# Uniform three-duo cadence for the one-hot row picks, and a later count-copy / page-move schedule on the scalar engine in the edge sweep

A Trainium2 kernel in raw Bass, reviewed for correctness before it was run.

## The reference

~~~python
import numpy as np
import jax
import jax.numpy as jnp
def _softmax(x, axis=-1):
    return jax.nn.softmax(x, axis=axis)
def _gelu(x):
    return jax.nn.gelu(x, approximate=True)
def _silu(x):
    return jax.nn.silu(x)
def _sigmoid(x):
    return jax.nn.sigmoid(x)
def _layernorm(x, axis=-1, eps=1e-05):
    m = jnp.mean(x, axis=axis, keepdims=True)
    v = jnp.var(x, axis=axis, keepdims=True)
    return (x - m) / jnp.sqrt(v + eps)
def _scatter_add(tgt, idx, src, axis=0):
    return tgt.at[idx].add(src)
def _segment_sum(src, seg, n):
    return jax.ops.segment_sum(src, seg, n)
kernel_name = 'mk_gnn_resnorm_d4_gnn_r32_c984d5'
def setup_inputs(seed: int=0):
    np.random.seed(seed)
    _w = jnp.asarray
    def _rec_inputs():
        import jax
        import jax.numpy as jnp
        _gk = jax.random.key(seed)
        x = -0.0009044 + 1 * jax.random.normal(jax.random.fold_in(_gk, 1), (3125, 32), jnp.float32)
        src = jax.random.randint(jax.random.fold_in(_gk, 2), (100000,), 0, 3125, jnp.int32)
        dst = jax.random.randint(jax.random.fold_in(_gk, 3), (100000,), 0, 3125, jnp.int32)
        _o = jnp.argsort(dst, stable=True)
        src = src[_o]
        dst = dst[_o]
        edge_type_86 = jax.random.randint(jax.random.fold_in(_gk, 13), (100000,), 0, 86, jnp.int32)
        return (x, src, dst, edge_type_86)
    x, src, dst, edge_type_86 = _rec_inputs()
    def _L0_gnn_setup():
        import jax, jax.numpy as jnp
        import numpy as np
        N_NODES = 50000
        N_EDGES = 25000
        INP_DIM = 32
        OUT_DIM = 32
        ATTN_DIM = 32
        NUM_RELS = 86
        NUM_BASES = 16
        GAMMA = 0.0
        key = jax.random.key(seed)
        ks = jax.random.split(key, 12)
        return {'h': jax.random.normal(ks[0], (N_NODES, INP_DIM), jnp.float32), 'weight': jax.random.normal(ks[1], (NUM_BASES, INP_DIM, OUT_DIM), jnp.float32), 'w_comp': jax.random.normal(ks[2], (NUM_RELS, NUM_BASES), jnp.float32), 'self_loop_weight': jax.random.normal(ks[3], (INP_DIM, OUT_DIM), jnp.float32), 'A1_w': jax.random.normal(ks[4], (ATTN_DIM, INP_DIM), jnp.float32), 'A1_b': jax.random.normal(ks[5], (ATTN_DIM,), jnp.float32), 'A2_w': jax.random.normal(ks[6], (ATTN_DIM, INP_DIM), jnp.float32), 'A2_b': jax.random.normal(ks[7], (ATTN_DIM,), jnp.float32), 'rel_emb': jax.random.normal(ks[8], (NUM_RELS, ATTN_DIM), jnp.float32), 'src': jax.random.randint(ks[9], (N_EDGES,), 0, N_NODES, jnp.int32), 'dst': jax.random.randint(ks[10], (N_EDGES,), 0, N_NODES, jnp.int32), 'etype': jax.random.randint(ks[11], (N_EDGES,), 0, NUM_RELS, jnp.int32)}
    _L0_gnn_all = _L0_gnn_setup()
    _L0_gnn_in = {k: v for k, v in _L0_gnn_all.items() if k in ('weight', 'w_comp', 'self_loop_weight', 'A1_w', 'A1_b', 'A2_w', 'A2_b', 'rel_emb')}
    del _L0_gnn_all
    def _L1_gnn_setup():
        import jax, jax.numpy as jnp
        import numpy as np
        N_NODES = 50000
        N_EDGES = 50000
        D_FEAT = 32
        key = jax.random.key(seed)
        kx, ke = jax.random.split(key)
        x = jax.random.normal(kx, (N_NODES, D_FEAT), dtype=jnp.float32)
        edge_index = jax.random.randint(ke, (2, N_EDGES), 0, N_NODES, dtype=jnp.int64)
        return {'x': x, 'edge_index': edge_index, 'num_nodes': N_NODES}
    _L1_gnn_all = _L1_gnn_setup()
    _L1_gnn_in = {k: v for k, v in _L1_gnn_all.items() if k in ()}
    del _L1_gnn_all
    def _L2_gnn_setup():
        import jax, jax.numpy as jnp
        import numpy as np
        N_NODES = 3125
        N_EDGES = 50000
        DIM1 = 32
        LEAKY_SLOPE = 0.01
        key = jax.random.key(seed)
        k1, k2, k3, k4 = jax.random.split(key, 4)
        h = jax.random.normal(k1, (N_NODES, DIM1), dtype=jnp.float32)
        attn_w = jax.random.normal(k2, (2 * DIM1,), dtype=jnp.float32) * (1.0 / np.sqrt(2 * DIM1))
        src = jax.random.randint(k3, (N_EDGES,), 0, N_NODES, dtype=jnp.int32)
        dst = jax.random.randint(k4, (N_EDGES,), 0, N_NODES, dtype=jnp.int32)
        return {'h': h, 'attn_w': attn_w, 'src': src, 'dst': dst}
    _L2_gnn_all = _L2_gnn_setup()
    _L2_gnn_in = {k: v for k, v in _L2_gnn_all.items() if k in ('attn_w',)}
    del _L2_gnn_all
    def _L3_gnn_setup():
        import jax, jax.numpy as jnp
        import numpy as np
        N_NODES = 3125
        N_EDGES = 50000
        D_FEAT = 32
        K = 10
        ALPHA = 0.1
        key = jax.random.key(seed)
        k1, k2, k3 = jax.random.split(key, 3)
        feat = jax.random.normal(k1, (N_NODES, D_FEAT), dtype=jnp.float32)
        src = jax.random.randint(k2, (N_EDGES,), 0, N_NODES, dtype=jnp.int64)
        dst = jax.random.randint(k3, (N_EDGES,), 0, N_NODES, dtype=jnp.int64)
        return {'feat': feat, 'src': src, 'dst': dst}
    _L3_gnn_all = _L3_gnn_setup()
    _L3_gnn_in = {k: v for k, v in _L3_gnn_all.items() if k in ()}
    del _L3_gnn_all
    return {'x': x, 'src': src, 'dst': dst, 'edge_type_86': edge_type_86, 'L0_gnn_weight': _L0_gnn_in['weight'], 'L0_gnn_w_comp': _L0_gnn_in['w_comp'], 'L0_gnn_self_loop_weight': _L0_gnn_in['self_loop_weight'], 'L0_gnn_A1_w': _L0_gnn_in['A1_w'], 'L0_gnn_A1_b': _L0_gnn_in['A1_b'], 'L0_gnn_A2_w': _L0_gnn_in['A2_w'], 'L0_gnn_A2_b': _L0_gnn_in['A2_b'], 'L0_gnn_rel_emb': _L0_gnn_in['rel_emb'], 'L2_gnn_attn_w': _L2_gnn_in['attn_w']}
def reference(x, src, dst, edge_type_86, L0_gnn_weight, L0_gnn_w_comp, L0_gnn_self_loop_weight, L0_gnn_A1_w, L0_gnn_A1_b, L0_gnn_A2_w, L0_gnn_A2_b, L0_gnn_rel_emb, L2_gnn_attn_w):
    import jax
    import jax.numpy as jnp
    def _L0_gnn_ref(h, weight, w_comp, self_loop_weight, A1_w, A1_b, A2_w, A2_b, rel_emb, src, dst, etype):
        import jax, jax.numpy as jnp
        import numpy as np
        N_NODES = 50000
        N_EDGES = 25000
        INP_DIM = 32
        OUT_DIM = 32
        ATTN_DIM = 32
        NUM_RELS = 86
        NUM_BASES = 16
        GAMMA = 0.0
        E = src.shape[0]
        N = h.shape[0]
        x = h[src]
        y = h[dst]
        c = w_comp[etype]
        xb = jnp.einsum('ei,bio->ebo', x, weight)
        msg = jnp.einsum('eb,ebo->eo', c, xb)
        x_hat = x @ A1_w.T + A1_b
        y_hat = y @ A2_w.T + A2_b + rel_emb[etype]
        scale = jnp.sqrt(jnp.asarray(INP_DIM, h.dtype))
        a = jnp.tanh(jax.nn.relu(jnp.sum(x_hat * y_hat, axis=-1) / scale))
        a = jnp.where(a > GAMMA, a, jnp.zeros_like(a))
        nei = jax.ops.segment_sum(a[:, None] * msg, dst, num_segments=N)
        last_e = jax.ops.segment_max(jnp.arange(E, dtype=jnp.int32), dst, num_segments=N)
        last_e = jnp.clip(last_e, 0, E - 1)
        curr = h[src[last_e]] @ self_loop_weight
        in_deg = jax.ops.segment_sum(jnp.ones((E,), h.dtype), dst, num_segments=N)
        h_new = jnp.where((in_deg > 0)[:, None], nei + curr, jnp.zeros_like(nei))
        return jax.nn.relu(h_new)
    def _L1_gnn_ref(x, edge_index, num_nodes):
        import jax, jax.numpy as jnp
        import numpy as np
        N_NODES = 50000
        N_EDGES = 50000
        D_FEAT = 32
        src = edge_index[0]
        dst = edge_index[1]
        msgs = x[src]
        out = jax.ops.segment_sum(msgs, dst, num_segments=num_nodes)
        return out
    def _L2_gnn_ref(h, attn_w, src, dst):
        import jax, jax.numpy as jnp
        import numpy as np
        N_NODES = 3125
        N_EDGES = 50000
        DIM1 = 32
        LEAKY_SLOPE = 0.01
        N, d = h.shape
        s_src = h @ attn_w[:d]
        s_dst = h @ attn_w[d:]
        e = s_src[src] + s_dst[dst]
        e = jnp.where(e >= 0, e, LEAKY_SLOPE * e)
        m = jax.ops.segment_max(e, dst, num_segments=N)
        ex = jnp.exp(e - m[dst])
        denom = jax.ops.segment_sum(ex, dst, num_segments=N)
        alpha = ex / denom[dst]
        out = jax.ops.segment_sum(h[src] * alpha[:, None], dst, num_segments=N)
        return out
    def _L3_gnn_ref(feat, src, dst):
        import jax, jax.numpy as jnp
        import numpy as np
        N_NODES = 3125
        N_EDGES = 50000
        D_FEAT = 32
        K = 10
        ALPHA = 0.1
        n = feat.shape[0]
        ones = jnp.ones(src.shape[0], dtype=feat.dtype)
        out_deg = jax.ops.segment_sum(ones, src, num_segments=n)
        in_deg = jax.ops.segment_sum(ones, dst, num_segments=n)
        src_norm = jnp.clip(out_deg, 1.0, None) ** (-0.5)
        dst_norm = jnp.clip(in_deg, 1.0, None) ** (-0.5)
        feat0 = feat
        def step(f, _):
            f = f * src_norm[:, None]
            agg = jax.ops.segment_sum(f[src], dst, num_segments=n)
            f = agg * dst_norm[:, None]
            f = (1.0 - ALPHA) * f + ALPHA * feat0
            return (f, None)
        feat, _ = jax.lax.scan(step, feat, None, length=K)
        return feat
    edge_index = jnp.stack([src, dst])
    x = _layernorm(x + _L0_gnn_ref(x, L0_gnn_weight, L0_gnn_w_comp, L0_gnn_self_loop_weight, L0_gnn_A1_w, L0_gnn_A1_b, L0_gnn_A2_w, L0_gnn_A2_b, L0_gnn_rel_emb, src, dst, edge_type_86), axis=-1)
    x = _layernorm(x + _L1_gnn_ref(x, edge_index, 3125), axis=-1)
    x = _layernorm(x + _L2_gnn_ref(x, L2_gnn_attn_w, src, dst), axis=-1)
    x = _layernorm(x + _L3_gnn_ref(x, src, dst), axis=-1)
    return x
_drawn_inputs = setup_inputs
def setup_inputs(seed=0):
    import zlib
    import numpy as np
    out = dict(_drawn_inputs(seed))
    spreads = {}
    factors = {}
    for name, (base, spread) in spreads.items():
        noise = np.random.default_rng([zlib.crc32(name.encode()), seed]).standard_normal(out[name].shape)
        drawn = base * np.exp(spread * noise) if base else spread * noise
        out[name] = jnp.asarray(drawn.astype(out[name].dtype))
    for name, factor in factors.items():
        out[name] = (out[name] * factor).astype(out[name].dtype)
    return out
~~~

## The kernel before

This version passed the check below.

Parts that the change does not touch are left out, as marked.

~~~python
from contextlib import ExitStack
from math import sqrt
import concourse.bass as bass
from concourse import mybir
F32, I32 = mybir.dt.float32, mybir.dt.int32
I8, BF16, F16, FP8, U8 = mybir.dt.int8, mybir.dt.bfloat16, mybir.dt.float16, mybir.dt.float8e4, mybir.dt.uint8
ALU, ACT, AX = mybir.AluOpType, mybir.ActivationFunctionType, mybir.AxisListType
P = 128
NODES, FEAT = 3125, 32
BLOCKS = -(-NODES // P)
NODES_PAD = BLOCKS * P
EDGES = 100000
TILES = -(-EDGES // P)
RELS, BASES = 86, 16
ROW = 64
BANK = 512
CHUNKS = [(c, min(BANK, NODES - c)) for c in range(0, NODES, BANK)]
PER_BANK = BANK // ROW
STEPS, ALPHA = 10, 0.1
SLOPE, EPS = 0.01, 1e-5
FAR = 1e30
REL_ROW = FEAT + FEAT * FEAT
EDGE_COLS = 4
EDGES_PAD = TILES * P
SLOTS = 4
GROUPS = -(-TILES // SLOTS)
WINDOW = SLOTS * P
GROUPED = GROUPS * WINDOW
PAGE = 20
STARTS = (0, 1, 5, 9)
WIDTH = 11
HOTS = WIDTH + 1
PAIR_DSTS = (8, WIDTH, WIDTH, HOTS)
PAIRS = PAGE * BLOCKS
DUO = 2
DUOS = GROUPS // DUO
WIDE = DUO * SLOTS
LINE = 4
LINES = GROUPS // LINE
LINE_DUOS = LINE // DUO
LINE_BUFS = 3
BATCH = 4
BATCHES = GROUPS // BATCH
BATCH_DUOS = BATCH // DUO
AHEAD = 11
SIDES = 14
PAGES = 5
DELAY = 2
ROW_PAGES = 6
STORE_DELAY = SIDES + 10
LINE_ROWS = 98
LINE_GROUPS = GROUPS // LINE_ROWS
NOWHERE = NODES_PAD - 1
PICK_WIDE = 4
PICK_DEEP = -(-BLOCKS // PICK_WIDE)
PICK_RING = 4
PICK_SCALE = 128.0
PICK_LIMIT = 500.0
PICK_UNITS = ((2, 2, 2, 1), (3, 2, 2))
def pick_plan():
    starts, units, picked, at = [], {}, [], 1
    while at + len(PICK_UNITS[len(picked) % 2]) + 1 < DUOS:
        c, deep = len(picked), 0
        for d, n in enumerate(PICK_UNITS[c % 2]):
            units[at + d] = [(c, j) for j in range(deep, deep + n)]
            deep += n
        assert deep == PICK_DEEP
        starts.append(at)
        at += len(PICK_UNITS[c % 2])
        picked.append(at + 1)
    return starts, units, picked
PICK_STARTS, UNITS_AT, PICKED = pick_plan()
PICKS = len(PICKED)
PICK_READ_AT = {d - 1: c for c, d in enumerate(PICKED)}
CODES_AT = {c if c < 2 else DUO * PICK_STARTS[c - 1] + SIDES: c for c in range(PICKS)}
assert len(CODES_AT) == PICKS
PICK_TURN = sum(len(units) for units in PICK_UNITS)
PICK_SETS = [(n, len(PICK_UNITS), PICK_TURN) for n in range(len(PICK_UNITS))]
FIRST_STORED = 5
FIRST_SIDES = FIRST_STORED * P // PAGE - 1
MIXES = BASES + 1
QUARTERS = P // FEAT
PER_QUARTER = BASES // QUARTERS
MIX_COLS = PER_QUARTER + 1
assert QUARTERS * PER_QUARTER == BASES
SCORED = FEAT + 1
REL_COLS = SCORED + BASES
SIDE = RELS + PAGE
PROJ = 2 * FEAT + SCORED
PROJ_AT, PROJ_PER_BANK = 100, 5
assert LINES * LINE == GROUPS == BATCHES * BATCH and PAIRS <= BANK and LINE_ROWS * LINE_GROUPS == GROUPS
assert DUOS * DUO == GROUPS and LINE_DUOS * DUO == LINE and BATCH_DUOS * DUO == BATCH == LINE and PICKED[-1] < DUOS
ADJ_COLS = BLOCKS * P
ADJ_MAX = 8
PARTS = 2 * FEAT + 1
PART_SCALE = 128.0
SET = 4
SETS = -(-BLOCKS // SET)
SUM_AT = 72
SOFT = FEAT + 1
SOFT_SCALE = 8192.0
SOFT_PER_BANK = 7
MASKS = 4
BY_SCALAR = range(2, BLOCKS, 3)
ALL_BUT_LOWEST = -16843010
ALL_LEAD = 6
DEGREES_BEFORE = (1, 3, 15, 25)
PIECE, PIECES = 1024, 2
SRC_NORM_MAX, DST_NORM_MAX = 0.945, 100.0
SUM_BANKS = 8 - SET
EARLY = 5 * SET
def final_after(cols):
    return GROUPS - 2 - (NODES - PAGE - cols) // PAGE
P_REL, P_SUM, P_MAX, P_SOFT, P_OUTDEG, P_PROP = range(6)
ROWS_GATHERED = {P_REL: 3, P_SUM: 1, P_MAX: 2, P_SOFT: 2, P_OUTDEG: 0, P_PROP: 1}
SUM_COLS = {P_REL: FEAT, P_SUM: FEAT + 1, P_SOFT: FEAT + 1, P_OUTDEG: 1, P_PROP: FEAT}
def rows_of(b):
    return min(P, NODES - b * P)
class Chain:
    def __init__(self, eng, sem):
        self.eng, self.sem, self.count, self.loops = eng, sem, 0, []
    def value(self):
        total = self.count
        for var, per_turn, _, _ in self.loops:
            total = var * per_turn + total
        return total
    def link(self, instruction):
        self.step(instruction)
        self.wait()
    def step(self, instruction):
        instruction.then_inc(self.sem, 1)
        self.count += 1
    def wait(self):
        self.eng.wait_ge(self.sem, self.value())
    def enter(self, var, turns, per_turn):
        self.loops.append((var, per_turn, turns, self.count))
    def leave(self):
        _, per_turn, turns, start = self.loops.pop()
        assert self.count - start == per_turn, (self.count - start, per_turn)
        self.count = start + turns * per_turn
class Carver:
    def __init__(self, whole, words):
        self.whole, self.words, self.at = whole, words, 0
    def cut(self, cols, dt=F32, n=P, n0=0):
        size = {F32: 4, I32: 4, BF16: 2, F16: 2, FP8: 1, U8: 1}[dt]
        words = -(-cols * size // 4)
        ap = self.whole[n0:n0 + n, self.at:self.at + words]
        self.at += words
        assert self.at <= self.words, (self.at, self.words)
        return (ap if dt == F32 else ap.bitcast(dt))[:, 0:cols]
def gnn(nc, x_pad, edges, src_cols, pick_rows, dst_cols, next_cols, bases, dst_rows_in, rel_rows_in, a1_rows, a2_rows, rel_emb_cols,
         weight, w_comp, w_comp_t, self_loop, a1_t, a2_t, rel_emb, attn_w, out):
    ctx = ExitStack()
    with ctx:
        def sb(name, shape, dt=F32):
            return ctx.enter_context(nc.sbuf_tensor(name, shape, dt))
        def sem(name):
            return ctx.enter_context(nc.semaphore(name))
        feat_table = nc.dram_tensor("feat_table", [NODES_PAD, ROW], F32, kind="Internal").ap()
        dst_table = nc.dram_tensor("dst_table", [NODES_PAD, FEAT], F32, kind="Internal").ap()
        dst_parts = nc.dram_tensor("dst_parts", [NODES_PAD, 3 * REL_COLS], BF16, kind="Internal").ap()
        agg_table = nc.dram_tensor("agg_table", [NODES_PAD, FEAT], F32, kind="Internal").ap()
        line_table = nc.dram_tensor("line_table", [2, GROUPED], BF16, kind="Internal").ap()
        pick_table = nc.dram_tensor("pick_table", [PICKS, DUO * WINDOW], F16, kind="Internal").ap()
        rel_table = nc.dram_tensor("rel_table", [RELS, REL_ROW], F32, kind="Internal").ap()
        x = sb("x", [P, BLOCKS, FEAT])
        rows = sb("rows", [P, BLOCKS, ROW])
        dst_rows = sb("dst_rows", [P, BLOCKS, FEAT])
        agg = sb("agg", [P, BLOCKS, FEAT + 1])
# ... lines 170 to 194 left out
        ADJ_WORDS = -(-BLOCKS * ADJ_COLS // 4)
# ... lines 196 to 211 left out
        ARENA = 23880
# ... lines 213 to 219 left out
        side = stay.cut(SIDES * 3 * REL_COLS, BF16, n=SIDE).rearrange("p (u j c) -> p u j c", u=SIDES, j=3)
        codes = stay.cut(2 * DUO * WINDOW, F16).rearrange("p (h e) -> p h e", h=2)
        pick_mask = stay.cut(PICKS * WIDE * PICK_WIDE, F16).rearrange("p (c k w) -> p c k w", c=PICKS, k=WIDE)
        pick = Carver(aggT, NODES_PAD)
        pick.at = NODES_PAD - 2 * PICK_DEEP * PICK_WIDE * FEAT // 2
        x_parts = pick.cut(2 * PICK_DEEP * PICK_WIDE * FEAT, F16).rearrange("p (t b f) -> p t b f", t=2, f=FEAT)
        pick.at = 0
        pick_hot = pick.cut(PICK_RING * DUO * WINDOW, F16).rearrange("p (j e) -> p j e", j=PICK_RING)
        q_parts = aggT[:, 0:BLOCKS * 3 * REL_COLS // 2 + 1].bitcast(BF16)[:, 0:BLOCKS * 3 * REL_COLS]\
            .rearrange("p (b j c) -> p b j c", b=BLOCKS, j=3)
# ... lines 230 to 257 left out
        mixed = sweep.cut(2 * WIDE * HOTS * MIXES).rearrange("p (h k d m) -> p h k d m", h=2, k=WIDE, d=HOTS)
        picked = sweep.cut(WIDE * PICK_WIDE * FEAT)
        sumsT = sweep.cut(2 * BATCH * PAGE * MIX_COLS).rearrange("p (h m d) -> p h m d", h=2, m=MIX_COLS)
        squares = sweep.cut(PAIRS, FP8)
# ... lines 262 to 264 left out
        agg_rows = sweep.cut(ROW_PAGES * FEAT, n=BATCH * PAGE).rearrange("p (h f) -> p h f", f=FEAT)
        nothing = sweep.cut(DUO * PAGE * MIX_COLS, BF16, n=1)
        square_sums = sweep.cut(GROUPS)
        COUNTS, FETCHED, MIXED, PICK_AT_BANK, SMALL = [bank * BANK for bank in (0, 2, 4, 6, 7)]
        MOVED = MIXED + BANK + BANK - FEAT
# ... lines 270 to 281 left out
        NODE_WORDS = NODES_PAD // 4
# ... lines 283 to 302 left out
        ps = ctx.enter_context(nc.psum_tensor("ps", [P, 8 * BANK], F32))
# ... lines 304 to 385 left out
        LOADS = 13
        EDGE_LOADS = 5
        CONSTANTS = 7
        serial = {p: p * TILES for p in range(6)}
        summed = [p for p in range(6) if p != P_MAX]
        nth_sum = {p: n + 1 for n, p in enumerate(summed)}
        TABLES = {P_REL: 2, P_SUM: 3, P_MAX: 5, P_SOFT: 6, P_OUTDEG: 6, P_PROP: 7}
        def either(eng, if_sorted, if_counted, otherwise):
# ... lines 394 to 409 left out
        def _(sp):
# ... lines 411 to 424 left out
            loads.append((mix[(QUARTERS - 1) * FEAT:P, PER_QUARTER, :], self_loop))
            assert len(loads) == LOADS
            for dst, src in loads:
                sp.dma_start(dst, src).then_inc(inputs_loaded, 16)
# ... lines 429 to 439 left out
            def run_sweep():
# ... lines 441 to 450 left out
                for g in range(GROUPS):
                    if g in CODES_AT:
                        c = CODES_AT[g]
                        if c >= 2:
                            sp.wait_ge(pick_hots, (c - 1) * PICK_DEEP)
                        sp.dma_start(codes[:, c % 2, :], pick_table[c:c + 1, :].to_broadcast([P, DUO * WINDOW]))\
                          .then_inc(code_in[c % 2], 16)
                    if g >= SIDES:
                        sp.wait_ge(fetched, (g - SIDES) // DUO + 1)
                    if g == FIRST_SIDES:
                        sp.wait_ge(parts_stored, 16)
# ... lines 462 to 477 left out
            def run_dense():
                by_block = out.rearrange("(b p) f -> p b f", p=P)
                for nth, (b0, b1) in enumerate(((0, EARLY), (EARLY, BLOCKS))):
                    sp.wait_ge(result_ready, nth + 1)
                    sp.dma_start(by_block[:, b0:b1, :], x[:, b0:b1, :]).then_inc(stored, 16)
# ... lines 483 to 511 left out
        def _(pool):
# ... lines 513 to 537 left out
            def run_sweep():
                for d in range(AHEAD, DUOS):
                    if d not in PICKED:
                        pool.wait_ge(mixed_used, d - AHEAD + 1)
# ... lines 542 to 582 left out
        def _(pe):
# ... lines 584 to 605 left out
            def run_sweep():
                pe.wait_ge(sweep_cleared, 1)
                def fetch(d):
# ... lines 609 to 613 left out
                    for k in range(WIDE):
                        g = d * DUO + k // SLOTS
                        if k % SLOTS == 0:
                            pe.wait_ge(side_in[g % SIDES], 16 * (g // SIDES + 1))
# ... lines 618 to 623 left out
                def count(g):
                    k0 = g % DUO * SLOTS
                    if k0 == 0:
                        pe.wait_ge(pairs_ready, g // DUO + 1)
                    at = COUNTS + g % 2 * BANK
                    if g >= 2:
                        pe.wait_ge(counts_copied, g - 1)
                    if g >= 1:
                        before, k = (g - 1) // DUO % 2, (g - 1) % DUO * SLOTS + SLOTS - 1
                        nc.tensor.matmul(ps[:, at:at + BLOCKS], row_hot[:, before, k, :],
                                         pair_hot[:, before, k, WIDTH * BLOCKS:HOTS * BLOCKS], start=True, stop=False)                          .then_inc(pairs_used, 1)
                    h, counted_to = g // DUO % 2, 1 if g else 0
                    for k in range(SLOTS):
                        first, end = STARTS[k], STARTS[k] + min(PAIR_DSTS[k], WIDTH)
# ... lines 638 to 644 left out
                def clear_mixed(at):
                    n = DUO * PAGE * MIX_COLS
                    nc.tensor.matmul(ps[:, at:at + n], nothing[:, 0:P], nothing[:, 0:n], start=True, stop=False)
                def mix_product(at, r, first, width, rows_of_slot, factors, last):
# ... lines 649 to 652 left out
                def sum_mixed(d):
                    pe.wait_ge(mixed_ready, d + 1)
                    at, h, u = MIXED + d % 2 * BANK, d % 2, d % AHEAD
                    for k in range(WIDE):
                        first = k // SLOTS * PAGE + STARTS[k % SLOTS]
                        width = HOTS if k == SLOTS - 1 else WIDTH
                        for r in range(QUARTERS):
                            mm = mix_product(at, r, first, width, xp[:, u, k, 0:FEAT], mixed[:, h, k, 0:width, :],
                                             k == WIDE - 1)
                    if d + 1 < DUOS:
                        if d >= 1:
                            pe.wait_ge(sumsT_copied, d)
# ... lines 665 to 692 left out
                fetch(0)
                for g in range(DUO):
                    count(g)
                for d in range(DUOS):
                    if d + 1 < DUOS:
                        fetch(d + 1)
                        for g in range((d + 1) * DUO, (d + 2) * DUO):
                            count(g)
                    if d % BATCH_DUOS == 0 and d >= BATCH_DUOS:
# ... lines 702 to 709 left out
            def run_dense():
# ... lines 711 to 731 left out
                def neighbour_sum(before, half, cols):
                    parts_before = before - SETS + len(halves)
                    for n in range(SETS):
                        blocks = range(n * SET, min((n + 1) * SET, BLOCKS))
# ... lines 736 to 777 left out
                for b in range(ALL_LEAD):
                    all_sums(b)
                pe.wait_ge(score_row_copied, len(CHUNKS))
                pe.wait_ge(soft_parts_ready, 2)
                for b in range(BLOCKS):
# ... lines 783 to 828 left out
                                              start=True, stop=True)
                    mm.then_inc(top_out, 1)
                for p in range(P_PROP):
                    pe.wait_ge(table_ready[p], 1)
                    if p != P_MAX:
                        edge_sums(p, (nth_sum[p] - 1) * TILES)
                        to_nodes(p, nth_sum[p])
                    if p == P_REL:
                        top_to_nodes(1)
                        pe.wait_ge(last_in, 16 * 2 * BLOCKS)
                        pe.wait_ge(top_copied, 1)
                        for b in range(BLOCKS):
                            mm = nc.tensor.matmul(ps[0:FEAT, b * P:(b + 1) * P], last_row[:, b, 0:FEAT], ident[:],
                                                  start=True, stop=True)
                        mm.then_inc(lastT_out, 1)
                        pe.wait_ge(lastT_ready, 1)
                        for b in range(BLOCKS):
                            mm = nc.tensor.matmul(ps_block(b, FEAT), lastT[:, b * P:(b + 1) * P], sl[:],
                                                  start=True, stop=True)
                        mm.then_inc(current_out, 1)
                    if p == P_MAX:
                        top_to_nodes(2)
                with pe.Fori(0, STEPS) as s:
                    pe.wait_ge(table_ready[P_PROP], s + 1)
                    edge_sums(P_PROP, s * TILES + (nth_sum[P_PROP] - 1) * TILES)
                    to_nodes(P_PROP, s + nth_sum[P_PROP])
            either(pe, run_sweep, run_dense, run_general)
        @block.scalar
        def _(act):
            a = nc.scalar
            act.dma_start(x[:], x_pad.rearrange("(b p) f -> p b f", p=P)).then_inc(x_loaded, 16)
            act.wait_ge(inputs_loaded, 16 * LOADS)
            act.wait_ge(x_loaded, 16)
            act.wait_ge(small_out, 1)
            a.copy(a12[:, 2 * FEAT:PROJ], ps[0:SCORED, SMALL:SMALL + SCORED])
            a.copy(rel_side[:, 0:SCORED], ps[0:RELS, SMALL + 64:SMALL + 64 + SCORED]).then_inc(small_copied, 1)
            a.copy(rows[:, :, 0:FEAT], x[:])
            for nth, c in enumerate(range(0, NODES_PAD, BANK)):
                w = min(BANK, NODES_PAD - c)
                act.wait_ge(xT_out, nth + 1)
                a.copy(xT[0:FEAT, c:c + w], ps[0:FEAT, c:c + w]).then_inc(xT_ready, 1)
            for n in range(BLOCKS // PROJ_PER_BANK):
                act.wait_ge(projected, n + 1)
                last = a.copy(q_whole[:, n * PROJ_PER_BANK:(n + 1) * PROJ_PER_BANK, :], proj_blocks(n, 2 * FEAT, PROJ))
            last.then_inc(q_made, 1)
            for n in range(BLOCKS // PROJ_PER_BANK):
                own = slice(n * PROJ_PER_BANK, (n + 1) * PROJ_PER_BANK)
                a.copy(rows[:, own, FEAT:ROW], proj_blocks(n, 0, FEAT))
                last = a.copy(dst_rows[:, own, :], proj_blocks(n, FEAT, 2 * FEAT))
            last.then_inc(rows_made, 1)
            act.wait_ge(parts_split, 1)
            act.dma_start(dst_parts.rearrange("(b p) (j c) -> p b j c", p=P, j=3)[:, FIRST_STORED:BLOCKS],
                          q_parts[:, FIRST_STORED:BLOCKS]).then_inc(parts_stored, 16)
            def run_sweep():
                act.wait_ge(sweep_cleared, 1)
                act.wait_ge(lines_stored, 16)
                load_lines(act, 1)
                def copy_counts(g):
                    act.wait_ge(counts_out, g + 1)
                    at = COUNTS + g % 2 * BANK
                    a.activation(squares, ps[:, at:at + PAIRS], ACT.Square, saturate=False,
                                 accum_out=square_sums[:, g:g + 1])\
                     .then_inc(squared, 1)
                    if g >= PAGES:
                        act.wait_ge(pages_moved, g - PAGES + 1)
                    a.activation(pages[:, g % PAGES], ps[:, at:at + PAIRS].rearrange("p (d b) -> p b d", d=PAGE), ACT.Copy,
                                 saturate=False).then_inc(counts_copied, 1)
                    act.wait_ge(squared, g + 1)
                def copy_sums(d):
                    act.wait_ge(mixed_used, d + 1)
                    c, n = d // BATCH_DUOS, d % BATCH_DUOS
                    if n == 0 and c >= 2:
                        act.wait_ge(moved_out, c - 1)
                    at = MIXED + d % 2 * BANK
                    a.copy(sumsT[:, c % 2, :, n * DUO * PAGE:(n + 1) * DUO * PAGE],
                           ps[:, at:at + DUO * PAGE * MIX_COLS].rearrange("p (d m) -> p m d", m=MIX_COLS))\
                     .then_inc(sumsT_copied, 1)
                def copy_moved(c):
                    act.wait_ge(moved_out, c + 1)
                    if c >= ROW_PAGES:
                        act.wait_ge(rows_paged, 16 * BATCH * (c - ROW_PAGES + 1))
                    a.copy(agg_rows[:, c % ROW_PAGES, :], ps[0:BATCH * PAGE, MOVED:MOVED + FEAT]).then_inc(moved_copied, 1)
                def move_page(g):
                    base = act.value_load(base_t[0:1, g:g + 1], min_val=0, max_val=NODES_PAD - PAGE)
                    act.wait_ge(counts_copied, g + 1)
                    if g >= 1:
                        act.wait_ge(pages_moved, g)
                    a.activation(adj_bytes[:, :, bass.ds(base, PAGE)], page_bytes[:, g % PAGES], ACT.Copy)\
                     .then_inc(pages_moved, 1)
                PIECES_FROM = [-(-(final_after(PIECE * (e + 1)) + 1) // DUO) for e in range(PIECES)]
                assert all(at + BLOCKS <= until for at, until in zip(PIECES_FROM, PIECES_FROM[1:] + [DUOS]))
                def count_piece(n):
                    e, b = n // BLOCKS, n % BLOCKS
                    if b == 0:
                        act.wait_ge(pages_moved, final_after(PIECE * (e + 1)) + 1)
                    if n >= 1:
                        act.wait_ge(pieces_out, n)
                    a.activation(counted[:, 0:PIECE], adj[:, b, e * PIECE:(e + 1) * PIECE], ACT.Copy, saturate=False,
                                 accum_out=src_counts[:, e, b:b + 1]).then_inc(pieces_out, 1)
                load_lines(act, 2)
                for g in range(DUO):
                    copy_counts(g)
                for d in range(DUOS):
                    act.wait_ge(score_ready, d + 1)
                    a.activation(weight_e[:, d % 2, :], score[:, d % 2, :], ACT.Tanh, scale=1.0 / sqrt(FEAT))                     .then_inc(weight_ready, 1)
                    if d >= 1:
                        copy_sums(d - 1)
                    c = d // LINE_DUOS
                    if d % LINE_DUOS == 0 and c >= 1 and c + 2 < LINES:
                        act.wait_ge(fetched, d)
                        load_lines(act, c + 2)
                    if d % BATCH_DUOS == 0 and d >= BATCH_DUOS:
                        copy_moved(d // BATCH_DUOS - 1)
                    for g in range(d * DUO, (d + 1) * DUO):
                        if g + DELAY < GROUPS:
                            copy_counts(g + DELAY)
                        move_page(g)
                    for e, at in enumerate(PIECES_FROM):
                        if 0 <= d - at < BLOCKS:
                            count_piece(e * BLOCKS + d - at)
                copy_sums(DUOS - 1)
                copy_moved(BATCHES - 1)
            def run_dense():
                def root(nth, b0=0, b1=BLOCKS):
                    act.wait_ge(d_root_in, nth)
                    a.activation(stat[:, 2, b0:b1], stat[:, 1, b0:b1], ACT.Sqrt, bias=eps[:], scale=1.0 / FEAT)\
                     .then_inc(d_root_out, 1)
                def out_degrees(first, last):
                    for b in range(first, last):
                        a.activation(counted[:, 0:NODES - PIECE * PIECES], adj[:, b, PIECE * PIECES:NODES], ACT.Copy, saturate=False,
                                     accum_out=src_counts[:, PIECES, b:b + 1]).then_inc(degree_out, 1)
                        act.wait_ge(degree_out, b + 1)
                first, second, third, fourth = DEGREES_BEFORE
                act.wait_ge(pieces_out, PIECES * BLOCKS)
                a.activation(spare[:], eps[:], ACT.Sqrt)
                out_degrees(0, first)
                root(1, 0, EARLY)
                out_degrees(first, second)
                root(2, EARLY, BLOCKS)
                out_degrees(second, third)
                root(3)
                out_degrees(third, fourth)
                def copy_score_row(first, last):
                    for c in range(first, last):
                        at, w = CHUNKS[c]
                        act.wait_ge(score_row_out, c + 1)
                        a.copy(score_row[:, at:at + w], ps[:, at:at + w]).then_inc(score_row_copied, 1)
                def high_parts(nth, e):
                    act.wait_ge(scaled_ready, nth)
                    a.copy(soft_parts[:, :, 0, e, :], scaled[:, e]).then_inc(high_ready, 1)
                a.activation(spare[:], eps[:], ACT.Exp)
                act.wait_ge(arguments_ready, 1)
                a.activation(by_src[:, 1, :], level, ACT.Exp, scale=SLOPE)
                a.activation(by_src[:, 0, :], level, ACT.Exp).then_inc(factors_ready, 1)
                copy_score_row(0, 2)
                high_parts(1, 1)
                copy_score_row(2, 4)
                high_parts(2, 0)
                copy_score_row(4, len(CHUNKS))
                a.activation(by_dst.rearrange("p e b -> p (e b)"), by_dst.rearrange("p e b -> p (e b)"), ACT.Exp)\
                 .then_inc(factors_ready, 1)
                act.wait_ge(score_row_copied, len(CHUNKS))
                done = fourth
                for n, b in enumerate(BY_SCALAR):
                    if n >= 2:
                        act.wait_ge(above_ready, BY_SCALAR[n - 2] + 1)
                    a.activation(mask_signs[:, 2 + n % 2, 0:NODES], score_row[:, 0:NODES], ACT.Sign, bias=least[:, b:b + 1],
                                 scale=-1.0).then_inc(scalar_masks, 1)
                    if n >= 1 and done < BLOCKS:
                        out_degrees(done, done + 1)
                        done += 1
                out_degrees(done, BLOCKS)
                act.wait_ge(d_root_in, 4)
                a.activation(src_norm[:], src_norm[:], ACT.Sqrt)
                a.activation(dst_norm[:], dst_norm[:], ACT.Sqrt).then_inc(d_root_out, 1)
                for n, (b0, b1) in enumerate(normed):
                    act.wait_ge(tail_root_in, n + 1)
                    a.activation(stat[:, 2, b0:b1], stat[:, 1, b0:b1], ACT.Sqrt, bias=eps[:], scale=1.0 / FEAT)\
                     .then_inc(tail_root_out, 1)
            def run_general():
                with act.Fori(0, TILES) as t:
                    act.wait_ge(score_out, t + 1)
                    nc.scalar.activation(score_g[:, 1:2], score_g[:, 0:1], ACT.Tanh, scale=1.0 / sqrt(FEAT))\
                       .then_inc(weight_out, 1)
                for n in (1, 2):
                    act.wait_ge(root_in, n)
                    nc.scalar.activation(stat[:, 2, :], stat[:, 1, :], ACT.Sqrt, bias=eps[:], scale=1.0 / FEAT)\
                       .then_inc(root_out, 1)
                with act.Fori(0, TILES) as t:
                    act.wait_ge(score_out, t + (TILES + 1))
                    nc.scalar.activation(score_g[:, 1:2], score_g[:, 0:1], ACT.Exp).then_inc(weight_out, 1)
                act.wait_ge(root_in, 3)
                nc.scalar.activation(stat[:, 2, :], stat[:, 1, :], ACT.Sqrt, bias=eps[:], scale=1.0 / FEAT)\
                   .then_inc(root_out, 1)
                act.wait_ge(root_in, 4)
                nc.scalar.activation(src_norm[:], src_norm[:], ACT.Sqrt).then_inc(root_out, 1)
                nc.scalar.activation(dst_norm[:], dst_norm[:], ACT.Sqrt).then_inc(root_out, 1)
                act.wait_ge(root_in, 5)
                nc.scalar.activation(stat[:, 2, :], stat[:, 1, :], ACT.Sqrt, bias=eps[:], scale=1.0 / FEAT)\
                   .then_inc(root_out, 1)
            either(act, run_sweep, run_dense, run_general)
        @block.vector
        def _(dve):
            v = nc.vector
            chain = Chain(dve, vector_steps)
            link = chain.link
            def spread(per_node, cols):
                return per_node.unsqueeze(2).to_broadcast([P, BLOCKS, cols])
            def norm_start(link):
                link(v.tensor_reduce(stat[:, 0, :], x[:], AX.X, ALU.add))
                link(v.tensor_scalar(stat[:, 0, :], stat[:, 0, :], -1.0 / FEAT, None, ALU.mult))
                link(v.tensor_tensor(x[:], x[:], spread(stat[:, 0, :], FEAT), ALU.add))
                link(v.tensor_tensor(work[:], x[:], x[:], ALU.mult))
                link(v.tensor_reduce(stat[:, 1, :], work[:], AX.X, ALU.add))
            def norm_end(link):
                link(v.reciprocal(stat[:, 3, :], stat[:, 2, :]))
                link(v.tensor_tensor(x[:], x[:], spread(stat[:, 3, :], FEAT), ALU.mult))
# ... lines 1046 to 1150 left out
            def run_sweep():
# ... lines 1152 to 1167 left out
                def slots_of(per_slot, d):
                    return per_slot[:, d * DUO:(d + 1) * DUO]
                def make_rows(d):
                    n = [P, WIDE, P // 2, 2]
# ... lines 1172 to 1175 left out
                def make_pairs(d, k0, k1):
                    if k0 == 0 and d >= 2:
                        dve.wait_ge(pairs_used, (d - 1) * DUO)
                    for k in range(k0, k1):
                        n = PAIR_DSTS[k % SLOTS] * BLOCKS
                        last = v.tensor_scalar(pair_hot[:, d % 2, k, 0:n], pair_no[:, 0:n],
                                               pair_of[:, d * DUO + k // SLOTS, k % SLOTS:k % SLOTS + 1], None, ALU.is_equal)
                    if k1 == WIDE:
                        last.then_inc(pairs_ready, 1)
# ... lines 1185 to 1216 left out
                def make_pick_hot(c, j):
# ... lines 1218 to 1225 left out
                    v.tensor_scalar(pick_hot[:, u % PICK_RING, :], codes[:, c % 2, :], pick_no[:, j:j + 1], None, ALU.is_equal)\
                     .then_inc(pick_hots, 1)
                picked_of = picked.rearrange("p (k w f) -> p k w f", k=WIDE, w=PICK_WIDE)
                def mask_picked(c):
                    dve.wait_ge(pick_used, PICK_DEEP * (c + 1))
                    n = [P, WIDE * PICK_WIDE, FEAT]
                    step(v.tensor_tensor(picked.rearrange("p (w f) -> p w f", f=FEAT),
                                         ps[:, PICK_AT_BANK:PICK_AT_BANK + WIDE * PICK_WIDE * FEAT]
                                         .rearrange("p (w f) -> p w f", f=FEAT),
# ... lines 1235 to 1247 left out
                make_lines(1)
                for d in range(DUOS):
                    c, own = d // LINE_DUOS, UNITS_AT.get(d, [])
                    picked_now, more = PICK_READ_AT.get(d), d + 1 < DUOS
                    products_of(d)
                    if more:
# ... lines 1254 to 1285 left out
            def run_dense():
# ... lines 1287 to 1320 left out
                HIGH, LOW, COUNT = slice(0, FEAT), slice(FEAT, 2 * FEAT), slice(2 * FEAT, PARTS)
# ... lines 1322 to 1342 left out
                link(v.memset(above_words[:, :, -(-NODES // 4):NODE_WORDS], 0))
                for c, (b0, b1) in enumerate(soft_chunks):
                    sums = ps[:, layer_at(b0):layer_at(b0) + (b1 - b0) * PARTS].rearrange("p (k c) -> p k c", c=PARTS)
                    dve.wait_ge(set_summed, c + 1)
# ... lines 1347 to 1377 left out
                for nth, e in ((1, 1), (2, 0)):
                    dve.wait_ge(high_ready, nth)
                    link(v.tensor_tensor(soft_parts[:, :, 1, e, :], scaled[:, e], soft_parts[:, :, 0, e, :], ALU.subtract))
                    dve.sem_inc(soft_parts_ready, 1)
                dve.wait_ge(score_row_copied, len(CHUNKS))
                own_blocks = [b for b in range(BLOCKS) if b not in BY_SCALAR]
                words = -(-NODES // 4)
                def make_mask(n):
                    if n < len(own_blocks):
                        b = own_blocks[n]
                        v.tensor_scalar(mask_bytes[:, n % 2, 0:NODES], score_row[:, 0:NODES], least[:, b:b + 1], 255.0,
# ... lines 1389 to 1464 left out
                def end_set(n):
                    nth = len(halves) + n
                    scale_rows(nth)
                    if normed[nth][1] in (EARLY, BLOCKS):
                        dve.sem_inc(result_ready, 1)
                def propagate(s):
                    for n in range(SETS):
                        b0, b1 = set_blocks(n)
                        new = work[:, b0:b1, :]
                        dve.wait_ge(set_summed, len(soft_chunks) + s * SETS + n + 1)
                        link(v.tensor_reduce(new, first_parts(n) if s == 0 else both_parts(n), AX.X, ALU.add))
                        dve.sem_inc(set_read, 1)
# ... lines 1477 to 1480 left out
                        else:
                            link(v.tensor_tensor(new, new, over(last_keep, b0, b1), ALU.mult))
                            link(v.scalar_tensor_tensor(out=x[:, b0:b1, :], in0=x[:, b0:b1, :], scalar=1.0 + ALPHA, in1=new,
                                                        op0=ALU.mult, op1=ALU.add))
                            center(len(halves) + n)
                            if n >= 1:
                                end_set(n - 1)
# ... lines 1488 to 1491 left out
            def run_general():
# ... lines 1493 to 1654 left out
                PER_STEP = 3 * TILES + len(CHUNKS) + 4 + 3
# ... lines 1656 to 1676 left out
def kernel(**inputs):
# ... lines 1678 to 1684 left out
    edges[EDGES:, 0:2] = NOWHERE
    for c, name in enumerate(("src", "dst", "edge_type_86")):
        edges[:EDGES, c] = np.asarray(inputs[name])
    grouped = np.zeros((GROUPED, 3), np.int32)
# ... lines 1689 to 1698 left out
    arrays = {
        "x_pad": x_pad, "edges": edges,
        "src_cols": columns(grouped[:, 0]), "pick_rows": grouped[:, 0].reshape(DUOS, DUO * WINDOW)[PICKED], "dst_cols": columns(grouped[:, 1]), "next_cols": columns(after), "bases": bases,
        "dst_rows_in": grouped[:, 1].reshape(LINE_ROWS, -1), "rel_rows_in": grouped[:, 2].reshape(LINE_ROWS, -1),
        "a1_rows": with_bias("L0_gnn_A1_w", "L0_gnn_A1_b").T, "a2_rows": with_bias("L0_gnn_A2_w", "L0_gnn_A2_b").T,
# ... lines 1704 to 1714 left out
    aps = {k: nc.dram_tensor(k, a.shape, mybir.dt.from_np(a.dtype), kind="ExternalInput").ap()
           for k, a in arrays.items()}
    out = nc.dram_tensor("out", [NODES_PAD, FEAT], F32, kind="ExternalOutput").ap()
# ... lines 1718 to 1721 left out
~~~

## The change

The pick plan becomes one repeating unit pattern, `((3, 2, 2),)`. A duo's source rows then come from one-hot products every third duo, instead of alternating gaps of four and three, and fewer duos need an indirect gather. On the scalar engine, the sweep copies each group's counts one group ahead rather than two, and moves each page two groups after its counts were copied. ACT should then spend less time waiting on the newest counts and on its own page copies.

~~~diff
--- before.py
+++ after.py
@@ -55,19 +55,19 @@
 PICK_DEEP = -(-BLOCKS // PICK_WIDE)
 PICK_RING = 4
 PICK_SCALE = 128.0
 PICK_LIMIT = 500.0
-PICK_UNITS = ((2, 2, 2, 1), (3, 2, 2))
+PICK_UNITS = ((3, 2, 2),)
 def pick_plan():
     starts, units, picked, at = [], {}, [], 1
-    while at + len(PICK_UNITS[len(picked) % 2]) + 1 < DUOS:
+    while at + len(PICK_UNITS[len(picked) % len(PICK_UNITS)]) + 1 < DUOS:
         c, deep = len(picked), 0
-        for d, n in enumerate(PICK_UNITS[c % 2]):
+        for d, n in enumerate(PICK_UNITS[c % len(PICK_UNITS)]):
             units[at + d] = [(c, j) for j in range(deep, deep + n)]
             deep += n
         assert deep == PICK_DEEP
         starts.append(at)
-        at += len(PICK_UNITS[c % 2])
+        at += len(PICK_UNITS[c % len(PICK_UNITS)])
         picked.append(at + 1)
     return starts, units, picked
 PICK_STARTS, UNITS_AT, PICKED = pick_plan()
 PICKS = len(PICKED)
@@ -925,10 +925,9 @@
                         act.wait_ge(pieces_out, n)
                     a.activation(counted[:, 0:PIECE], adj[:, b, e * PIECE:(e + 1) * PIECE], ACT.Copy, saturate=False,
                                  accum_out=src_counts[:, e, b:b + 1]).then_inc(pieces_out, 1)
                 load_lines(act, 2)
-                for g in range(DUO):
-                    copy_counts(g)
+                copy_counts(0)
                 for d in range(DUOS):
                     act.wait_ge(score_ready, d + 1)
                     a.activation(weight_e[:, d % 2, :], score[:, d % 2, :], ACT.Tanh, scale=1.0 / sqrt(FEAT))                     .then_inc(weight_ready, 1)
                     if d >= 1:
@@ -938,12 +937,13 @@
                         act.wait_ge(fetched, d)
                         load_lines(act, c + 2)
                     if d % BATCH_DUOS == 0 and d >= BATCH_DUOS:
                         copy_moved(d // BATCH_DUOS - 1)
-                    for g in range(d * DUO, (d + 1) * DUO):
-                        if g + DELAY < GROUPS:
-                            copy_counts(g + DELAY)
-                        move_page(g)
+                    for g in range(d * DUO + 1, (d + 1) * DUO + 1):
+                        if g < GROUPS:
+                            copy_counts(g)
+                        if g >= DELAY:
+                            move_page(g - DELAY)
                     for e, at in enumerate(PIECES_FROM):
                         if 0 <= d - at < BLOCKS:
                             count_piece(e * BLOCKS + d - at)
                 copy_sums(DUOS - 1)
~~~

## The check

The check is the build for the chip, then a run in the instruction-level simulator with its race detector on. The run must end, and the outputs must be finite and agree with the reference within bounds. The ways it can end:

A. it passes
B. a data race: two accesses to the same memory (SBUF, PSUM or DRAM) that nothing orders, a PSUM bank conflict among them
C. a semaphore race: a wait that different increments can meet, or an increment or clear that is not ordered with a wait and can change what the wait sees
D. deadlock or hang: instructions wait on each other for ever, whether the build finds the cycle, the simulator stops, or the run times out
E. NaN or inf turns up in an output or on the way
F. wrong values: finite, but they differ from the reference by more than the check allows
G. a read of memory that was never written or still holds another tile's data, or an access out of bounds
H. the build refuses the kernel: no space, an operand or instruction that the hardware rules do not allow, or a check of the builder such as low-precision accumulation
I. the chip stops the program with an error

## The review, before the run

**Pick plan.** The constants are GROUPS = 196, DUOS = 98, BLOCKS = 25, PICK_DEEP = 7.
- 3 + 2 + 2 = 7, so `assert deep == PICK_DEEP` holds.
- Starts are 1, 4, …, 91, giving 31 picks (27 before). PICKED is 5, 8, …, 95, below DUOS.
- The last `CODES_AT` key is 2·88 + 14 = 190, below 196, and the keys are distinct.
- SP overwrites `codes[:, c % 2]` after `pick_hots >= (c - 1) * PICK_DEEP`, when pick c−2 has finished with that half.
- Start spacing of 3 and three units in one duo both occurred in the old plan. The ring of 4 and the `code_in` lead see nothing new.
- PICK_SETS becomes `[(0, 1, 3)]`, which matches PICKED = 5 + 3c.
- `pick_mask` grows by 4·32 F16 values, 64 words per partition. The arena's slack is not visible, so a carver assert is possible.

**Count banks and pages.** `count(g)` reuses bank g % 2 behind `pe.wait_ge(counts_copied, g - 1)`. `copy_counts` reuses a page slot behind `pages_moved >= g - PAGES + 1`. `move_page` waits for `counts_copied`. These data hazards are still ordered. The order of waits on ACT is what changed.

**PE against ACT, trip by trip.** PE's trip d runs `fetch(d + 1)`, `count(2d + 2)`, `count(2d + 3)`. Only then does it enter `if d % BATCH_DUOS == 0 and d >= BATCH_DUOS:`, where the finished batch is evidently moved and `moved_out` raised. `count(2d + 3)` needs `counts_copied >= 2d + 2`, so `copy_counts(2d + 1)` must be done.

Before the change, ACT had copied groups 0..2d+1 before trip d began: two up front, then g + 2 in each trip. PE could always finish both counts and reach the move.

After the change, ACT enters trip d with only groups 0..2d copied. `copy_counts(2d + 1)` is issued inside trip d, after `copy_moved(d // BATCH_DUOS - 1)`, which starts with `act.wait_ge(moved_out, c + 1)`.

- Trip 0: ACT copies 1 and 2. There is no `copy_moved`. PE's `count(3)` is satisfied by copy 1.
- Trip 1: ACT copies 3 and 4. PE's `count(5)` is satisfied by copy 3.
- Trip 2, ACT: tanh, `copy_sums(1)`, then `copy_moved(0)`, which waits for `moved_out >= 1`. `counts_copied` is 5.
- Trip 2, PE: `count(6)` needs 5 and passes. `count(7)` needs 6 and waits for `copy_counts(5)`, which sits behind `copy_moved(0)` on ACT.

PE raises `moved_out` only after `count(7)`. An earlier move is implausible, because batch 0 needs `sumsT` of duo 1, which ACT copies only in its own trip 2. Each engine waits on the other, and DVE, Pool and SP soon stall behind them.

**Tail of the page moves.** The last trip has g = 195 and 196, so it issues `move_page(193)` and `move_page(194)`. After the loop come only `copy_sums(DUOS - 1)` and `copy_moved(BATCHES - 1)`; nothing issues `move_page(195)`. `pages_moved` would stop at 195. Group 195 holds 160 real edges (99840 to 99999). Even without the cycle, a wait for all 196 pages would hang, or the last few nodes would lose neighbours. `count_piece` does not notice: its later threshold is 143.

**Other checks.** `squared` and `counts_copied` still rise once per group, and g < GROUPS guards the copy. Dtypes, PSUM layout and arithmetic are unchanged. `pages` has 5 slots and now needs about three, which is safe.

**Least trust:** `copy_moved` placed ahead of the delayed `copy_counts` in ACT's trip, against the two counts ahead of the move in PE's trip.

Chances: A 2%, B 2%, C 1%, D 87%, E 1%, F 3%, G 1%, H 3%, I 0%.

Forecast: D

## The result

The version deadlocked.

~~~text
DeadlockException: Deadlock detected!
simulate(): machine quiescent with 49 timeline(s) still parked — deadlock:
  core 0 I-30535: parked on SemWait { wait: SyncWait { sync_type: semaphore, id: 172, ant_name: Some("moved_out"), wait_mode: sem_ge_imm, wait_value: Some(1), wait_reg: None }, receive_overhead_ns: 8 }
  core 0 I-30537: parked on DeviceAcquire { device: Engine { engine: Activation, component: WAIT_STAGE }, role: OTHER, parts: DeviceParts { mask: 65535, mode: 0 } }
  core 0 I-30539: parked on DeviceAcquire { device: Engine { engine: Activation, component: WAIT_STAGE }, role: OTHER, parts: DeviceParts { mask: 65535, mode: 0 } }
  core 0 I-30542: parked on DeviceAcquire { device: Engine { engine: Activation, component: WAIT_STAGE }, role: OTHER, parts: DeviceParts { mask: 65535, mode: 0 } }
  core 0 I-35453: parked on SemWait { wait: SyncWait { sync_type: semaphore, id: 168, ant_name: Some("weight_ready"), wait_mode: sem_ge_imm, wait_value: Some(4), wait_reg: None }, receive_overhead_ns: 7 }
  core 0 I-35455: parked on DeviceAcquire { device: Engine { engine: DVE, component: WAIT_STAGE }, role: OTHER, parts: DeviceParts { mask: 65535, mode: 0 } }
  core 0 I-35457: parked on DeviceAcquire { device: Engine { engine: DVE, component: WAIT_STAGE }, role: OTHER, parts: DeviceParts { mask: 65535, mode: 0 } }
  core 0 I-35459: parked on DeviceAcquire { device: Engine { engine: DVE, component: WAIT_STAGE }, role: OTHER, parts: DeviceParts { mask: 65535, mode: 0 } }
  core 0 I-415: parked on SemWait { wait: SyncWait { sync_type: semaphore, id: 157, ant_name: Some("pick_hots"), wait_mode: sem_ge_imm, wait_value: Some(7), wait_reg: None }, receive_overhead_ns: 0 }
  core 0 I-6647: parked on SemWait { wait: SyncWait { sync_type: semaphore, id: 170, ant_name: Some("mixed_used"), wait_mode: sem_ge_imm, wait_value: Some(3), wait_reg: None }, receive_overhead_ns: 8 }
  core 0 I-8751: parked on DeviceAcquire { device: Engine { engine: PE, component: WAIT_STAGE }, role: OTHER, parts: DeviceParts { mask: 65535, mode: 0 } }
  core 0 I-8751: parked on SemWait { wait: SyncWait { sync_type: semaphore, id: 166, ant_name: Some("counts_copied"), wait_mode: sem_ge_imm, wait_value: Some(6), wait_reg: None }, receive_overhead_ns: 29 }
  core 0 I-8752: parked on DeviceAcquire { device: Engine { engine: PE, component: WAIT_STAGE }, role: OTHER, parts: DeviceParts { mask: 65535, mode: 0 } }
  core 0 I-8753: parked on DeviceAcquire { device: Engine { engine: PE, component: WAIT_STAGE }, role: OTHER, parts: DeviceParts { mask: 65535, mode: 0 } }
[cut]
~~~

## The repair

A later version passed the same check. Against the failing version:

~~~diff
--- before.py
+++ after.py
@@ -930,28 +930,29 @@
                 for d in range(DUOS):
                     act.wait_ge(score_ready, d + 1)
                     a.activation(weight_e[:, d % 2, :], score[:, d % 2, :], ACT.Tanh, scale=1.0 / sqrt(FEAT))                     .then_inc(weight_ready, 1)
                     if d >= 1:
                         copy_sums(d - 1)
                     c = d // LINE_DUOS
                     if d % LINE_DUOS == 0 and c >= 1 and c + 2 < LINES:
                         act.wait_ge(fetched, d)
                         load_lines(act, c + 2)
-                    if d % BATCH_DUOS == 0 and d >= BATCH_DUOS:
-                        copy_moved(d // BATCH_DUOS - 1)
                     for g in range(d * DUO + 1, (d + 1) * DUO + 1):
                         if g < GROUPS:
                             copy_counts(g)
                         if g >= DELAY:
                             move_page(g - DELAY)
+                        if g % DUO and d % BATCH_DUOS == 0 and d >= BATCH_DUOS:
+                            copy_moved(d // BATCH_DUOS - 1)
                     for e, at in enumerate(PIECES_FROM):
                         if 0 <= d - at < BLOCKS:
                             count_piece(e * BLOCKS + d - at)
+                move_page(GROUPS - 1)
                 copy_sums(DUOS - 1)
                 copy_moved(BATCHES - 1)
             def run_dense():
                 def root(nth, b0=0, b1=BLOCKS):
                     act.wait_ge(d_root_in, nth)
                     a.activation(stat[:, 2, b0:b1], stat[:, 1, b0:b1], ACT.Sqrt, bias=eps[:], scale=1.0 / FEAT)\
                      .then_inc(d_root_out, 1)
                 def out_degrees(first, last):
                     for b in range(first, last):
~~~

## Which parts matter

Each of these was run through the same check:

- only the part of the repair at lines 939 to 940 (from `if d % BATCH_DUOS == 0 and d >= BATCH_DUOS:`) of the failing version: deadlocked, as before
- only the part of the repair at lines 946 to 946 (from `for e, at in enumerate(PIECES_FROM):`) of the failing version: deadlocked, as before
- only the part of the repair at lines 949 to 949 (from `copy_sums(DUOS - 1)`) of the failing version: deadlocked, as before
- the repair without its part at lines 939 to 940 (from `if d % BATCH_DUOS == 0 and d >= BATCH_DUOS:`) of the failing version: deadlocked, as before
- the repair without its part at lines 946 to 946 (from `for e, at in enumerate(PIECES_FROM):`) of the failing version: deadlocked, as before
- the repair without its part at lines 949 to 949 (from `copy_sums(DUOS - 1)`) of the failing version: deadlocked, as before

## Why

There are two faults, both in ACT's sweep schedule. The first produces the printed deadlock.

**The cycle.** In PE's trip d, `fetch(d + 1)` comes first, then `count(2d + 2)` and `count(2d + 3)`. After those comes the block under `if d % BATCH_DUOS == 0 and d >= BATCH_DUOS:`, which is left out above and evidently raises `moved_out`. From g = 2 on, `count(g)` needs `pe.wait_ge(counts_copied, g - 1)`.

In ACT's trip d of the failing version, the order is the tanh, `copy_sums(d - 1)`, the line load, `copy_moved(...)`, and only then `copy_counts(2d + 1)` and `copy_counts(2d + 2)`.

ACT copies group 0 before the loop, groups 1 and 2 in trip 0, and groups 3 and 4 in trip 1. It therefore enters trip 2 with `counts_copied` at 5. There `copy_moved(0)` waits for `moved_out` to reach 1, while `copy_counts(5)` stands behind it. On PE, `count(6)` needs 5 and passes. `count(7)` needs 6 and stands ahead of the move. Each engine holds what the other waits for.

The records agree. ACT is parked on `moved_out` with value 1. PE is parked on `counts_copied` with value 6, which is `count(7)`. A wait for `weight_ready` 4, beside parked DVE entries, shows that at most three tanh steps had run. As ACT's first `moved_out` wait is in trip 2, that puts ACT in trip 2, before the later `copy_sums` wait that would also ask for 1. The waits on `pick_hots` 7 and `mixed_used` 3 match SP's code load for c = 2 and Pool's loop at d = 13; they are followers.

The old schedule copied two groups up front and `g + DELAY` in each trip, so 2d + 2 groups were already copied when `copy_moved` stopped ACT.

**The missing page.** The loop ends at g = 196, so its last call is `move_page(194)`. Nothing calls `move_page(195)`, and `pages_moved` stops at 195.

**The repair.** The call removed at lines 939 to 940 returns inside the group loop, under `if g % DUO and ...`. In trip 2 it now follows `copy_counts(5)` and `move_page(3)`. In general, 2d + 2 groups are copied before the wait, which is what `count(2d + 3)` needs. This restores the order and removes the cycle.

`move_page(GROUPS - 1)` supplies the last page. The repair without it still deadlocks, so this second fault is real and independent, hidden behind the first.

All three parts are needed:
- Adding the new call or the last page while the old call stays leaves the cycle in place.
- Removing the old call without adding the new one leaves every batch but the last uncopied, and that deadlocks too.

The pick-plan edits are kept unchanged in the passing version, and neither fault above uses them.

**Not settled.** The messages of the part runs are not printed, so "as before" does not prove the same parked instructions in each. Which wait misses the 196th page is not shown, nor which wait starves when the batch copies are absent. The parked list is cut.

## On a chip

The harm would be real: the Trainium skill's overview, "Trainium Architecture — The Big Picture", says that engines run separate instruction streams synchronised only by semaphores, and "Debugging Trainium Hangs" lists an unsatisfiable set of semaphore waits as a cause of hangs. ACT and PE would wait on each other until the execution timeout. No chip run is shown.

## The review in hindsight

The review named the result and the cause. The deciding step was writing down how many groups ACT has copied on entering each trip ("ACT enters trip d with only groups 0..2d copied") and setting that against PE's `count(2d + 3)`, with `copy_moved` ahead of the missing copy. Its trip 2 numbers, `moved_out >= 1` on ACT and `count(7)` needing 6 on PE, are the two values in the tool's output.

It also found the lost `move_page(195)` from the loop bounds. The run of the repair without that line confirms it as a second deadlock. The review left open whether it would hang or lose neighbours; the run shows a hang.

One step was thinner than the rest. "The ring of 4 and the `code_in` lead see nothing new" was argued from spacings that occurred in the old plan, although the new plan repeats the short spacing every time. The passing version keeps that plan, so the conclusion stood.

## What to carry to other kernels

When a producer step is moved later in an in-order engine's trip, list every wait that now stands ahead of it. Compare the semaphore's value at each such wait with what the other engine needs before it can release that wait, and start at the first trip where the conditional wait appears. When a loop's lag changes, also count the first and last index that each call receives: here the drain lost one page, and that alone still deadlocked after the cycle was removed.
